# A change to a kernel

A Trainium2 kernel in raw Bass. Each change is traced through the code before it is run; then its result is given, and at the end why.

## The inputs

From the reference program:

~~~python
kernel_name = 'mk_metaformer_d1_conv_nchw2048_r4_f9501d'
_drawn_inputs = setup_inputs
def setup_inputs(seed: int=0):
    np.random.seed(seed)
    _w = jnp.asarray
    def _rec_inputs():
        import jax
        import jax.numpy as jnp
        _gk = jax.random.key(seed)
        x = -0.0003929 + 0.9999 * jax.random.normal(jax.random.fold_in(_gk, 1), (4, 512, 16, 32), jnp.float32)
        return x
    x = _rec_inputs()
    def _L0_conv_setup():
        import jax, jax.numpy as jnp
        import numpy as np
        B, L, H, D = (4, 512, 16, 32)
        KERNEL_SIZES = (3, 7, 15)
        C = H * D
        def _causal_dwconv(x_flat, w):
            k = w.shape[-1]
            return jax.lax.conv_general_dilated(x_flat, w, window_strides=(1,), padding=[(k - 1, 0)], dimension_numbers=('NCH', 'OIH', 'NCH'), feature_group_count=x_flat.shape[1])
        key = jax.random.key(seed)
        k0, k1, k2, k3, k4 = jax.random.split(key, 5)
        x = jax.random.normal(k0, (B, L, H, D), dtype=jnp.float32)
        w3 = jax.random.normal(k1, (C, 1, 3), dtype=jnp.float32) * 0.02
        w7 = jax.random.normal(k2, (C, 1, 7), dtype=jnp.float32) * 0.02
        w15 = jax.random.normal(k3, (C, 1, 15), dtype=jnp.float32) * 0.02
        bound = 1.0 / np.sqrt(3 * D)
        w_mix = jax.random.uniform(k4, (D, 3 * D), dtype=jnp.float32, minval=-bound, maxval=bound)
        return {'x': x, 'w3': w3, 'w7': w7, 'w15': w15, 'w_mix': w_mix}
    _L0_conv_all = _L0_conv_setup()
    _L0_conv_in = {k: v for k, v in _L0_conv_all.items() if k in ('w3', 'w7', 'w15', 'w_mix')}
    del _L0_conv_all
    def _L0_ffn_setup():
        import jax, jax.numpy as jnp
        import numpy as np
        NUM_EXPERTS = 8
        TOP_K = 2
        FFN_DIM = 512
        HIDDEN_DIM = 1024
        key = jax.random.key(seed)
        k0, k1, k2, k3, k4 = jax.random.split(key, 5)
        scale = 0.02
        return {'hidden_states': jax.random.normal(k0, (2, 256, FFN_DIM), dtype=jnp.float32), 'gate_w': jax.random.normal(k1, (NUM_EXPERTS, FFN_DIM), dtype=jnp.float32) * scale, 'w1': jax.random.normal(k2, (NUM_EXPERTS, FFN_DIM, HIDDEN_DIM), dtype=jnp.float32) * scale, 'w2': jax.random.normal(k3, (NUM_EXPERTS, HIDDEN_DIM, FFN_DIM), dtype=jnp.float32) * scale, 'w3': jax.random.normal(k4, (NUM_EXPERTS, FFN_DIM, HIDDEN_DIM), dtype=jnp.float32) * scale}
    _L0_ffn_all = _L0_ffn_setup()
    _L0_ffn_in = {k: v for k, v in _L0_ffn_all.items() if k in ('gate_w', 'w1', 'w2', 'w3')}
    del _L0_ffn_all
    return {'x': x, 'L0_conv_w3': _L0_conv_in['w3'], 'L0_conv_w7': _L0_conv_in['w7'], 'L0_conv_w15': _L0_conv_in['w15'], 'L0_conv_w_mix': _L0_conv_in['w_mix'], 'L0_ffn_gate_w': _L0_ffn_in['gate_w'], 'L0_ffn_w1': _L0_ffn_in['w1'], 'L0_ffn_w2': _L0_ffn_in['w2'], 'L0_ffn_w3': _L0_ffn_in['w3']}
def setup_inputs(seed=0):
    import zlib
    import numpy as np
    out = dict(_drawn_inputs(seed))
    spreads = {}
    factors = {'L0_conv_w3': 4.47, 'L0_conv_w7': 3.127}
    for name, (base, spread) in spreads.items():
        noise = np.random.default_rng([zlib.crc32(name.encode()), seed]).standard_normal(out[name].shape)
        drawn = base * np.exp(spread * noise) if base else spread * noise
        out[name] = jnp.asarray(drawn.astype(out[name].dtype))
    for name, factor in factors.items():
        out[name] = (out[name] * factor).astype(out[name].dtype)
    return out
~~~

## The kernel

This version passes the check below. Parts that the changes do not touch are left out, as marked.

~~~python
from contextlib import ExitStack
import concourse.bass as bass
from concourse import mybir
F32 = mybir.dt.float32
F32R = mybir.dt.float32r
I32 = mybir.dt.int32
ALU = mybir.AluOpType
ACT = mybir.ActivationFunctionType
AX_X = mybir.AxisListType.X
P = 128
NB = 4
L = 512
NQ = L // P
D = 32
NBLK = 16
TAPS = (3, 7, 15)
NS = len(TAPS)
LAGS = tuple(NQ * -(-(k + NQ - 1) // NQ) for k in TAPS)
TAP_AT = tuple(NBLK * sum(LAGS[n + 1:]) for n in range(NS))
PAD = max(LAGS) // NQ - 1
WB = 3
WC = 2 * LAGS[1] * D + LAGS[2] * D
XB = 4
NT = NBLK
E = 8
TILES = NT * 2 + E - 1
SLOT_TILES = 2 * -(-(TILES + 2) // 2)
UNITS = 6
TOKENS = NT * P
EPS_C = 1e-6
EPS_T = 1e-5
LONG = 5
STEPS = NS * LONG + NBLK - LONG
ORDER = (0, 1, 5, 2, 6, 3, 7, 4) + tuple(range(8, NT))
BATCHES = ((0, 8), (8, 12), (12, NT))
KB = 1024
RAW = (0, 8 * KB)
W_AT = 16 * KB
XT_AT = W_AT + 128 * KB
F_AT = XT_AT + 32 * KB
K_AT = F_AT + 16 * KB
HI_SLOT = (0, 1, 2, 3, 4, 14)
LO_SLOT = (5, 6, 7, 8, 13, 15)
RAW_SLOT = (9, 10, 11, 12)
HALO = NB * (PAD + P) * 4
def last_step(p):
    return NS * p + NS - 1 if p < LONG else p + 2 * LONG
def post_step(n):
    p = ORDER[n]
    return NS * LONG + p if p < LONG else last_step(p) + 1
def posts(t):
    return [n for n in range(NT) if post_step(n) == t]
def ended(t):
    return [p for p in range(NBLK) if last_step(p) == t]
def parts(t):
    if t < NS * LONG:
        order, head = (2 - t % NS,), NBLK - 1 - t // NS
    else:
        order, head = range(NS), NBLK - 1 - (t - 2 * LONG)
    return [(*divmod(NS * head + j, NBLK), j) for j in order]
def moment_bank(n):
    return 7 if n < BATCHES[0][1] and n % 2 else 4
def logit_bank(n):
    return 6 if BATCHES[1][0] <= n < BATCHES[1][1] else 5
def columns(t):
    return sum(LAGS[n] * D for n, _, _ in parts(t))
def metaformer(nc, xt, taps_d, mix_d, gate_d, units, out):
    with ExitStack() as ctx:
        def at(name, byte, shape, dt=F32):
            with ExitStack() as s:
                if byte:
                    s.enter_context(nc.sbuf_tensor(f"under_{name}", [P, byte // 4], F32))
                return s.enter_context(nc.sbuf_tensor(name, shape, dt))
        def sem(name):
            return ctx.enter_context(nc.semaphore(name))
        xn_dram = nc.dram_tensor("xn_rows", [TOKENS, L], F32, kind="Internal").ap()
        rows_of = [out[P * n:P * n + P, :].rearrange("(b d) (q i) -> (d q) b i", b=NB, q=NQ) for n in range(NT)]
        xn_of = [xn_dram[P * n:P * n + P, :].rearrange("(b d) (q i) -> (d q) b i", b=NB, q=NQ) for n in range(NT)]
        xs_hi = at("xs_hi", W_AT, [P, NBLK, NB, PAD + P], F32R)
        xs_lo = at("xs_lo", W_AT + 40 * KB, [P, NBLK, NB, PAD + P], F32R)
        small_at = W_AT + NBLK * HALO
        taps = at("taps", small_at, [P, NBLK * sum(LAGS)])
        mixT = at("mixT", small_at + 2560, [P, NS, D])
        xs = [at(f"xs{n}", small_at + 2944 + 2 * KB * n, [P, NB, P]) for n in range(2)]
        wc_at = W_AT + 40 * KB + NBLK * HALO
        wc = [at(f"wc{n}", wc_at + 4 * WC * n, [P, WC]) for n in range(WB)]
        wc_hi = [at(f"wc_hi{n}", wc_at + 4 * WC * (WB + n), [P, WC], F32R) for n in range(WB)]
        wc_lo = [at(f"wc_lo{n}", wc_at + 4 * WC * (2 * WB + n), [P, WC], F32R) for n in range(WB)]
        xnT = [at(f"xnT{n}", wc_at + 12 * WC * WB + 2 * KB * n, [P, NQ, P]) for n in range(2)]
        w_raw = ([at(f"w_raw{k}", RAW[k], [P, 4, 512]) for k in range(2)]
                 + [at(f"w_raw{2 + k}", W_AT + 8 * KB * s, [P, 4, 512]) for k, s in enumerate(RAW_SLOT)])
# ... lines 92 to 94 left out
        XT = [at(f"XT{r}", XT_AT + 2 * KB * r, [P, NB, P]) for r in range(NBLK)]
# ... lines 96 to 104 left out
        h = at("h", F_AT + 12 * KB, [P, 2, 512])
        xnb = [at(f"xnb{n}", F_AT + 2 * KB * n, [P, NB, P]) for n in range(XB)]
        h_at = F_AT + 12 * KB
        over = at("over", h_at, [P, E, 16])
# ... lines 109 to 114 left out
        def keep(name, shape, dt=F32):
            size = 4
            for n in shape[1:]:
                size *= n
            t = at(name, cursor[0], shape, dt)
            cursor[0] += -(-size // 32) * 32
            return t
        ident, below, ones, iota, sumq = (keep(n, [P, P]) for n in ("ident", "below", "ones", "iota", "sumq"))
        maskq = keep("maskq", [P, NQ])
        eps = keep("eps", [P, 2])
        thresholds = keep("thresholds", [P, 16])
        rank8 = keep("rank8", [P, E])
        earlier = keep("earlier", [P, E, E])
# ... lines 128 to 155 left out
        gate_lo = keep("gate_lo", [P, 2 * NT])
        bn6 = [keep(f"bn6_{n}", [P, NB, 6]) for n in range(4)]
        spread = [keep(f"spread{n}", [P, NB, NQ, 6]) for n in range(4)]
        mv = [keep(f"mv{n}", [P, NB, 2]) for n in range(6)]
        rs = [keep(f"rs{n}", [P, NB]) for n in range(6)]
        nb = [keep(f"nb{n}", [P, NB]) for n in range(6)]
        B = [ctx.enter_context(nc.psum_tensor(f"bank{n}", [P, 512], F32)) for n in range(8)]
        x_in = [sem(f"x_in{r}") for r in range(NBLK)]
# ... lines 164 to 170 left out
        wc_ready, wc_hi_out, wc_lo_out = sem("wc_ready"), sem("wc_hi_out"), sem("wc_lo_out")
        step_ps, resid = sem("step_ps"), sem("resid")
        t_spread, t_hop, t_var, t_sd, t_scale = (sem("t_spread"), sem("t_hop"), sem("t_var"), sem("t_sd"),
                                                 sem("t_scale"))
        xn_ready = sem("xn_ready")
        xn_st = [sem(f"xn_st{n}") for n in range(XB)]
        acc_st = [sem(f"acc_st{n}") for n in range(4)]
        spare_st = sem("spare_st")
        xnT_ps, xnT_out, logit_ps = sem("xnT_ps"), sem("xnT_out"), sem("logit_ps")
# ... lines 180 to 193 left out
        CONSTS = 8
        def high_half(eng, e, k):
            eng.wait_ge(raw_in[k], (e + 1) * 16)
            eng.activation(w_hi[k][:], w_raw[k][:], ACT.Copy).then_inc(hi_ready[k], 1)
        def low_half(eng, e, k):
            eng.wait_ge(hi_ready[k], e + 1)
            eng.tensor_tensor(w_lo[k][:], w_raw[k][:], w_hi[k][:], ALU.subtract).then_inc(lo_ready[k], 1)
        block = ctx.enter_context(nc.Block())
        @block.sync
        def _(sp):
            for r in range(NBLK):
                sp.dma_start(XT[r][:], xt[:, r, :, :]).then_inc(x_in[r], 16)
            def load_unit(e, k):
                sp.dma_start(w_raw[k][:], units[bass.ds(e, 1), k, :, :].rearrange("e p (c n) -> p (e c) n", c=4)
                             ).then_inc(raw_in[k], 16)
            for k in range(2):
                load_unit(0, k)
            def store_sum(p):
                sp.wait_ge(resid, p + 1)
                sp.dma_start(rows_of[ORDER.index(p)], XT[p][:]).then_inc(acc_st[p % 4], 16)
# ... lines 214 to 216 left out
            for t in range(NS * LONG, STEPS + 2):
                for p in ended(t - 1):
                    store_sum(p)
                for n in posts(t - 1):
                    sp.wait_ge(xn_ready, n + 1)
                    sp.dma_start(xn_of[n], xnb[n % XB][:]).then_inc(xn_st[n % XB], 16)
            sp.wait_ge(step_ps, STEPS)
            sp.wait_ge(wc_lo_out, STEPS)
            for k in range(2, UNITS):
                load_unit(0, k)
# ... lines 227 to 236 left out
        def _(pool):
            steps = [0]
            def then_next(ins):
                steps[0] += 1
                ins.then_inc(pool_step, 1)
                pool.wait_ge(pool_step, steps[0])
            groups = sumq[:].rearrange("p (d q) -> p d q", q=NQ)
            pool.memset(eps[:, 0:1], EPS_C)
            pool.memset(eps[:, 1:2], EPS_T)
            pool.memset(ones[:], 1.0).then_inc(consts, 1)
            then_next(pool.memset(ident[:], 0.0))
            pool.affine_select(out=ident[:], in_=ident[:], compare_op=ALU.not_equal, fill=1.0, base=0,
                               pattern=[[-1, P]], channel_multiplier=1).then_inc(consts, 1)
            pool.wait_ge(consts, 2)
            then_next(pool.affine_select(out=groups, in_=ones[:].rearrange("p (d q) -> p d q", q=NQ),
                                         compare_op=ALU.is_ge, fill=0.0, base=0,
                                         pattern=[[-NQ, D], [0, NQ]], channel_multiplier=1))
            pool.affine_select(out=groups, in_=groups, compare_op=ALU.is_ge, fill=0.0, base=NQ - 1,
                               pattern=[[NQ, D], [0, NQ]], channel_multiplier=-1).then_inc(consts, 1)
            def multiply_taps(t):
# ... lines 257 to 259 left out
                for n, blk, j in parts(t):
                    v, first = LAGS[n], TAP_AT[n] + LAGS[n] * blk
                    shape = [P, v // NQ, D, NQ]
                    ins = pool.tensor_tensor(
                        wc[t % WB][:, at_col:at_col + v * D].rearrange("p (a d q) -> p a d q", d=D, q=NQ),
                        taps[:, first:first + v].rearrange("p (a q) -> p a q", q=NQ).unsqueeze(2).broadcast_to(shape),
                        mixT[:, j, :].unsqueeze(1).unsqueeze(3).broadcast_to(shape), ALU.mult)
                    at_col += v * D
# ... lines 268 to 274 left out
            multiply_taps(2)
            pool.affine_select(out=below[:], in_=ones[:], compare_op=ALU.is_gt, fill=0.0, base=0,
                               pattern=[[1, P]], channel_multiplier=-1).then_inc(consts, 1)
            flat = dict(allow_small_or_imprecise_dtypes=True)
            pool.iota(iota[:], pattern=[[1, P]], base=0, channel_multiplier=0, **flat).then_inc(consts, 1)
            pool.iota(thresholds[:], pattern=[[P, 16]], base=0, channel_multiplier=0, **flat).then_inc(consts, 1)
# ... lines 281 to 283 left out
            pool.wait_ge(taps_in[1], 16)
            for t in range(WB, STEPS):
                multiply_taps(t)
            def gather(index):
                pool.indirect_dma_start(
                    out=xg[:].rearrange("p q i -> p (q i)"), out_offset=None, in_=xn_dram,
                    in_offset=bass.IndirectOffsetOnAxis(ap=index, axis=0)).then_inc(xg_in, 16)
            def pool_tile(t, t1, t2, following):
                last = pool.value_load(tile_last[0:1, bass.ds(t, 1)], min_val=0, max_val=1)
                def next_expert(k):
                    with pool.If_ne(last.val, 0):
                        low_half(pool, following, k)
                next_expert(1)
                pool.wait_ge(xg_ps, t2)
                pool.wait_ge(src_ready, 1)
                pool.tensor_copy(gather_at[:], src_i[:, bass.ds(t2, 1)]).then_inc(gather_index, 1)
                pool.wait_ge(xn_st[XB - 1], 16 * NT // XB)
                pool.wait_ge(gather_index, t2)
                gather(gather_at[:, 0:1])
# ... lines 303 to 307 left out
                pool.indirect_dma_start(
                    out=out, out_offset=bass.IndirectOffsetOnAxis(ap=add_at[:, 0:1], axis=0),
                    in_=y[:], in_offset=None, compute_op=ALU.add).then_inc(y_st, 16)
            for n in range(XB):
                pool.wait_ge(xn_st[n], 16 * NT // XB)
            for n in range(4):
                pool.wait_ge(acc_st[n], 16 * NBLK // 4)
# ... lines 315 to 328 left out
        def _(act):
# ... lines 330 to 334 left out
            def wc_high(t):
                cols = slice(0, columns(t))
                act.wait_ge(wc_ready, t + 1)
                if t >= WB:
                    act.wait_ge(step_ps, t - WB + 1)
                act.activation(wc_hi[t % WB][:, cols], wc[t % WB][:, cols], ACT.Copy).then_inc(wc_hi_out, 1)
            def x_deviation(r):
                act.wait_ge(x_var, r + 1)
                act.wait_ge(consts, 1)
                act.activation(rs[4 + r % 2][:], mv[4 + r % 2][:, :, 1], ACT.Sqrt, bias=eps[:, 0:1], scale=1.0).then_inc(x_sd, 1)
            def x_normal(r):
                act.wait_ge(x_scale, r + 1)
                if r >= 2:
                    act.wait_ge(x_lo_out, r - 1)
                for b in range(NB):
                    ins = act.activation(xs[r % 2][:, b, :], XT[r][:, b, :], ACT.Identity,
                                         bias=nb[4 + r % 2][:, b:b + 1], scale=rs[4 + r % 2][:, b:b + 1])
                ins.then_inc(x_norm, 1)
                act.wait_ge(x_norm, r + 1)
                act.wait_ge(pads, 1)
                act.activation(xs_hi[:, r, :, PAD:], xs[r % 2][:], ACT.Copy).then_inc(x_hi_out, 1)
            def token_turned(n):
                act.wait_ge(xnT_ps, n + 1)
                if n >= 2:
                    act.wait_ge(logit_ps, n - 1)
                act.activation(xnT[n % 2][:].rearrange("p q (b d) -> p b d q", d=D),
                               B[2 + n % 2][:].rearrange("p (b d q) -> p b d q", d=D, q=NQ),
                               ACT.Copy).then_inc(xnT_out, 1)
            def deviation(n):
                act.wait_ge(t_var, n + 1)
                act.activation(rs[n % 4][:], mv[n % 4][:, :, 1], ACT.Sqrt, bias=eps[:, 1:2], scale=1.0).then_inc(t_sd, 1)
            def normal(n):
                act.wait_ge(t_scale, n + 1)
                if n >= XB:
                    act.wait_ge(xn_st[n % XB], 16 * (n // XB))
                    act.wait_ge(xnT_ps, n - XB + 1)
                for b in range(NB):
                    ins = act.activation(xnb[n % XB][:, b, :], XT[ORDER[n]][:, b, :], ACT.Identity,
                                         bias=nb[n % 4][:, b:b + 1], scale=rs[n % 4][:, b:b + 1])
                ins.then_inc(xn_ready, 1)
            wc_high(0)
            x_deviation(0)
            x_normal(0)
            wc_high(1)
            for t in range(STEPS + 3):
                if t + 1 < NBLK:
                    x_deviation(t + 1)
                    x_normal(t + 1)
                for n in posts(t - 2):
                    token_turned(n)
                for n in posts(t - 1):
                    deviation(n)
                for n in posts(t - 1):
                    normal(n)
                if t + 2 < STEPS:
                    wc_high(t + 2)
                for k, freed in ((0, 22), (1, 24)):
                    if t == freed + 1:
                        act.wait_ge(step_ps, freed)
                        high_half(act, 0, k)
            for k in range(2, UNITS):
                high_half(act, 0, k)
            act.wait_ge(ex_in, 1)
            act.activation(ex[:], ex[:], ACT.Exp).then_inc(ex_out, 1)
            act.wait_ge(xg_ps, 1)
            act.activation(xT_hi[:], B[6][:].rearrange("p (q i) -> p q i", i=P), ACT.Copy).then_inc(xT_hi_out, 1)
            def act_tile(t, following):
                last = act.value_load(tile_last[0:1, bass.ds(t, 1)], min_val=0, max_val=1)
                def next_expert(*ks):
                    with act.If_ne(last.val, 0):
                        for k in ks:
                            act.wait_ge(unit_done, t * UNITS + (k + 1))
                            high_half(act, following, k)
                def silu(j):
                    act.wait_ge(unit_done, t * UNITS + (2 * j + 1))
                    act.activation(h[:, j, :], B[2 * j][:], ACT.Silu).then_inc(silu_out, 1)
                def hi(j):
                    act.wait_ge(hT_ps, t * 2 + (j + 1))
                    act.activation(hT_hi[:, j, :, :], B[4 + j][:].rearrange("p (c n) -> p c n", n=P),
                                   ACT.Copy).then_inc(hT_hi_out, 1)
                silu(0)
                next_expert(0, 1)
# ... lines 417 to 420 left out
                act.activation(xT_hi[:], B[6][:].rearrange("p (q i) -> p q i", i=P),
                               ACT.Copy).then_inc(xT_hi_out, 1)
                hi(1)
                next_expert(3, 4)
                act.wait_ge(unit_done, t * UNITS + UNITS)
                if isinstance(t, int):
                    act.wait_ge(gate_ready, 1)
                else:
                    act.wait_ge(y_st, t * 16)
                act.activation(y[:].rearrange("p (q i) -> p q i", i=P), B[7][:].rearrange("p (i q) -> p q i", q=NQ),
                               ACT.Copy, scale=slot_gate[:, bass.ds(t, 1)]).then_inc(y_out, 1)
                next_expert(5)
            act.wait_ge(tables_ready, 1)
# ... lines 434 to 440 left out
        def _(pe):
            def x_moments(r):
                pe.wait_ge(x_spread, r + 1)
                pe.matmul(B[6 + r % 2][:, 0:NB * NQ * 6], sumq[:], spread[r % 2][:].rearrange("p b q s -> p (b q s)"),
                          start=True, stop=True).then_inc(x_hop, 1)
            def t_moments(n):
                pe.wait_ge(t_spread, n + 1)
                pe.matmul(B[moment_bank(n)][:, 0:NB * NQ * 6], sumq[:],
                          spread[2 + n % 2][:].rearrange("p b q s -> p (b q s)"),
                          start=True, stop=True).then_inc(t_hop, 1)
            def conv(t, between):
                pe.wait_ge(x_lo_out, min(t + 1, NBLK))
                pe.wait_ge(wc_lo_out, t + 1)
                p = t // NS if t < NS * LONG else t - 2 * LONG
                opens, closes = t >= NS * LONG or t % NS == 0, last_step(p) == t
                if opens and p >= 2:
                    pe.wait_ge(resid, p - 1)
                out_bank = B[p % 2][:].rearrange("p (b i) -> p b i", i=P)
                at_col = 0
                for m, (n, blk, _) in enumerate(parts(t)):
                    if m == 1:
                        between()
                    count, r = LAGS[n] // NQ, NBLK - 1 - blk
                    for a in range(count):
                        cols, at_x = slice(at_col, at_col + P), slice(PAD - a, PAD - a + P)
                        first = opens and m == 0 and a == 0
                        final = closes and m == len(parts(t)) - 1 and a == count - 1
                        pe.matmul(out_bank, wc_hi[t % WB][:, cols], xs_hi[:, r, :, at_x], start=first, stop=False)
                        pe.matmul(out_bank, wc_hi[t % WB][:, cols], xs_lo[:, r, :, at_x], start=False, stop=False)
                        ins = pe.matmul(out_bank, wc_lo[t % WB][:, cols], xs_hi[:, r, :, at_x], start=False, stop=final)
                        at_col += P
                ins.then_inc(step_ps, 1)
            def turn(n):
                pe.wait_ge(xn_ready, n + 1)
                if n >= 2:
                    pe.wait_ge(xnT_out, n - 1)
                for b in range(NB):
                    ins = pe.transpose(B[2 + n % 2][:, P * b:P * b + P], xnb[n % XB][:, b, :], ident[:])
                ins.then_inc(xnT_ps, 1)
            def logit(n):
                pe.wait_ge(xnT_out, n + 1)
                for q in range(NQ):
                    ins = pe.matmul(B[logit_bank(n)][:, E * n:E * n + E], xnT[n % 2][:, q, :], gateT[:, q, :],
                                    start=(q == 0), stop=(q == NQ - 1))
                ins.then_inc(logit_ps, 1)
            def count(g):
                pe.wait_ge(mask_ready, g + 1)
                first, stop = BATCHES[g]
                for at_col, weights in ((0, below), (P, ones)):
                    for j in range(2):
                        ins = pe.matmul(B[7][:, at_col + E * first:at_col + E * stop], weights[:],
                                        masks[:, first:stop, j, :], start=(j == 0), stop=(j == 1))
                ins.then_inc(count_ps, 1)
            pe.wait_ge(consts, 3)
            x_moments(0)
            x_moments(1)
            pe.wait_ge(pads, 2)
            for t in range(STEPS + 3):
                if t == NS * LONG:
                    pe.wait_ge(consts, CONSTS)
                    pe.wait_ge(gate_in, 16)
                if t + 2 < NBLK:
                    x_moments(t + 2)
                for n in posts(t - 3):
                    logit(n)
                for n in posts(t - 1):
                    t_moments(n)
                for g, (_, stop) in enumerate(BATCHES):
                    if t == post_step(stop - 1) + 4:
                        count(g)
                def turns():
                    for n in posts(t - 2):
                        turn(n)
                if t >= STEPS or len(parts(t)) == 1:
                    turns()
                if t < STEPS:
                    conv(t, turns)
            logit(NT - 1)
            count(len(BATCHES) - 1)
            for a in range(2 * NT):
                if a % NT == 0:
                    pe.wait_ge(slots_hot, a // NT + 1)
                ins = pe.matmul(B[7][:, 0:SLOT_TILES], row_hot[:, a, :], hot_token[:, a, :],
                                start=(a == 0), stop=(a == 2 * NT - 1))
            ins.then_inc(slot_ps, 1)
            def slot_weights():
                pe.wait_ge(gates_hot, 1)
                for a in range(2 * NT):
                    ins = pe.matmul(B[5][:, 0:2 * SLOT_TILES], row_hot[:, a, :],
                                    hot_gate[:, a, :, :].rearrange("p v t -> p (v t)"),
                                    start=(a == 0), stop=(a == 2 * NT - 1))
                ins.then_inc(gate_ps, 1)
            def turn_tokens(n):
                pe.wait_ge(xg_in, n * 16)
                for q in range(NQ):
                    ins = pe.transpose(B[6][:, P * q:P * q + P], xg[:, q, :], ident[:])
                ins.then_inc(xg_ps, 1)
            def product(bank, stat_hi, stat_lo, k, c, start, stop):
                hi, lo = w_hi[k][:, c, :], w_lo[k][:, c, :]
                pe.matmul(B[bank][:], stat_hi, hi, start=start, stop=False)
                pe.matmul(B[bank][:], stat_hi, lo, start=False, stop=False)
                return pe.matmul(B[bank][:], stat_lo, hi, start=False, stop=stop)
            def pe_tile(t, split):
                def up(k):
                    pe.wait_ge(lo_ready[k], split)
                    for c in range(4):
                        ins = product(k, xT_hi[:, c, :], xT_lo[:, c, :], k, c, c == 0, c == 3)
                    ins.then_inc(unit_done, 1)
                def turn_h(j):
                    pe.wait_ge(h_out, t * 2 + (j + 1))
                    for c in range(4):
                        ins = pe.transpose(B[4 + j][:, P * c:P * c + P], h[:, j, P * c:P * c + P], ident[:])
                    ins.then_inc(hT_ps, 1)
                def down(j, chunks):
                    for c in chunks:
                        ins = product(7, hT_hi[:, j, c, :], hT_lo[:, j, c, :], 4 + j, c,
                                      j == 0 and c == 0, j == 1 and c == 3)
                    return ins
                pe.wait_ge(xT_lo_out, t + 1)
                up(0)
                up(1)
                if isinstance(t, int):
                    slot_weights()
                up(2)
                turn_h(0)
                up(3)
                turn_tokens(t + 2)
                pe.wait_ge(lo_ready[4], split)
                pe.wait_ge(hT_lo_out, t * 2 + 1)
                if not isinstance(t, int):
                    pe.wait_ge(y_out, t)
                down(0, (0,))
                turn_h(1)
                down(0, (1, 2, 3)).then_inc(unit_done, 1)
                pe.wait_ge(lo_ready[5], split)
                pe.wait_ge(hT_lo_out, t * 2 + 2)
                down(1, range(4)).then_inc(unit_done, 1)
            turn_tokens(1)
            pe_tile(0, 1)
            pe.wait_ge(tables_ready, 1)
            with pe.Fori(1, TILES) as t:
                split = pe.value_load(tile_expert[0:1, bass.ds(t, 1)], min_val=0, max_val=E)
                with pe.If_ne(split.val, 0):
                    pe_tile(t, split)
        @block.vector
        def _(dve):
            steps = [0]
            def then_next(ins):
                steps[0] += 1
                ins.then_inc(dve_step, 1)
                dve.wait_ge(dve_step, steps[0])
            def spread_moments(rows, slot):
                for b in range(NB):
                    ins = dve.bn_stats(bn6[slot][:, b, :], rows[:, b, :])
                then_next(ins)
                shape = [P, NB, NQ, 6]
                return dve.tensor_tensor(spread[slot][:], bn6[slot][:].unsqueeze(2).broadcast_to(shape),
                                         maskq[:].unsqueeze(1).unsqueeze(3).broadcast_to(shape), ALU.mult)
            def join_moments(bank, out_slot):
                for b in range(NB):
                    ins = dve.bn_aggr(mv[out_slot][:, b, :], B[bank][:, NQ * 6 * b:NQ * 6 * (b + 1)])
                return ins
            def scale_of(slot):
                then_next(dve.reciprocal(rs[slot][:], rs[slot][:]))
                return dve.scalar_tensor_tensor(out=nb[slot][:], in0=mv[slot][:, :, 0], scalar=-1.0, in1=rs[slot][:],
                                                op0=ALU.mult, op1=ALU.mult)
            def x_stats(r):
                dve.wait_ge(x_in[r], 16)
                if r >= 2:
                    dve.wait_ge(x_hop, r - 1)
                spread_moments(XT[r], r % 2).then_inc(x_spread, 1)
            def x_join(r):
                dve.wait_ge(x_hop, r + 1)
                join_moments(6 + r % 2, 4 + r % 2).then_inc(x_var, 1)
            def x_scales(r):
                dve.wait_ge(x_sd, r + 1)
                scale_of(4 + r % 2).then_inc(x_scale, 1)
            def x_low(r):
                dve.wait_ge(x_hi_out, r + 1)
                dve.wait_ge(pads, 2)
                dve.tensor_tensor(xs_lo[:, r, :, PAD:], xs[r % 2][:], xs_hi[:, r, :, PAD:], ALU.subtract).then_inc(x_lo_out, 1)
            def wc_low(t):
                cols = slice(0, columns(t))
                dve.wait_ge(wc_hi_out, t + 1)
                dve.tensor_tensor(wc_lo[t % WB][:, cols], wc[t % WB][:, cols], wc_hi[t % WB][:, cols],
                                  ALU.subtract).then_inc(wc_lo_out, 1)
            def add_conv(p):
                dve.wait_ge(step_ps, last_step(p) + 1)
                ins = dve.tensor_tensor(XT[p][:], B[p % 2][:].rearrange("p (b i) -> p b i", i=P), XT[p][:], ALU.add)
                ins.then_inc(resid, 1)
            def t_stats(n):
                dve.wait_ge(resid, ORDER[n] + 1)
                if n >= 2:
                    dve.wait_ge(t_hop, n - 1)
                spread_moments(XT[ORDER[n]], 2 + n % 2).then_inc(t_spread, 1)
            def t_join(n):
                dve.wait_ge(t_hop, n + 1)
                join_moments(moment_bank(n), n % 4).then_inc(t_var, 1)
            def t_scales(n):
                dve.wait_ge(t_sd, n + 1)
                scale_of(n % 4).then_inc(t_scale, 1)
            def pick_first(values, biggest, mask):
                shape = [P, values.shape[1], E]
                chosen, number = sel[:, 0:shape[1], :], pick[:, 0:shape[1]]
                ranks = rank8[:].unsqueeze(1).broadcast_to(shape)
                then_next(dve.tensor_tensor(chosen, values, biggest.unsqueeze(2).broadcast_to(shape), ALU.is_equal))
                then_next(dve.tensor_tensor(chosen, chosen, ranks, ALU.mult))
                then_next(dve.tensor_reduce(number, chosen, AX_X, ALU.max))
                return dve.tensor_tensor(mask, ranks, number.unsqueeze(2).broadcast_to(shape), ALU.is_equal)
            def mask_batch(g):
                first, stop = BATCHES[g]
                tiles, n = slice(first, stop), stop - first
                lg, top = logits[:, tiles, :], top1[:, tiles]
                dve.wait_ge(logit_ps, stop)
                then_next(dve.tensor_copy(lg, B[logit_bank(first)][:, E * first:E * stop].rearrange("p (t e) -> p t e", e=E)))
                then_next(dve.tensor_reduce(top, lg, AX_X, ALU.max))
                then_next(pick_first(lg, top, masks[:, tiles, 0, :]))
                then_next(dve.scalar_tensor_tensor(out=rest[:, 0:n, :], in0=masks[:, tiles, 0, :], scalar=-3.0e38, in1=lg,
                                                   op0=ALU.mult, op1=ALU.add))
                then_next(dve.tensor_reduce(top2[:, 0:n], rest[:, 0:n, :], AX_X, ALU.max))
                pick_first(rest[:, 0:n, :], top2[:, 0:n], masks[:, tiles, 1, :]).then_inc(mask_ready, 1)
            def rank_batch(g):
                first, stop = BATCHES[g]
                tiles, pairs, n = slice(first, stop), slice(2 * first, 2 * stop), stop - first
                dve.wait_ge(count_ps, g + 1)
                then_next(dve.tensor_copy(counts[:, :, tiles, :], B[7][:, 0:2 * P].rearrange(
                    "p (v t e) -> p v t e", v=2, e=E)[:, :, tiles, :]))
                for m in range(first, stop):
                    then_next(dve.tensor_tensor(running[:, m + 1, :], running[:, m, :], counts[:, 1, m, :], ALU.add))
                then_next(dve.tensor_tensor(base[:, tiles, :], counts[:, 0, tiles, :], running[:, tiles, :], ALU.add))
                shape = [P, n, 2, E]
                then_next(dve.tensor_tensor(picked[:, tiles, :, :], masks[:, tiles, :, :],
                                            base[:, tiles, :].unsqueeze(2).broadcast_to(shape), ALU.mult))
                then_next(dve.tensor_reduce(rank[:, pairs], picked[:, tiles, :, :].rearrange("p t j e -> p (t j) e"),
                                            AX_X, ALU.add))
                then_next(dve.tensor_copy(rank_i[:, 2, pairs], rank[:, pairs]))
                dve.tensor_scalar(rank_i[:, 0, pairs], rank_i[:, 2, pairs], 7, None, ALU.arith_shift_right)
                then_next(dve.tensor_scalar(rank_i[:, 1, pairs], rank_i[:, 2, pairs], P - 1, None, ALU.bitwise_and))
                then_next(dve.tensor_copy(rank_f[:, :, pairs], rank_i[:, 0:2, pairs]))
            def hot_rows(g):
                first, stop = BATCHES[g]
                pairs, n = slice(2 * first, 2 * stop), 2 * (stop - first)
                for p in range(first // 2, stop // 2):
                    dve.wait_ge(acc_st[p % 4], 16 * (p // 4 + 1))
                dve.wait_ge(spare_st, 16)
                return dve.tensor_tensor(row_hot[:, pairs, :], iota[:].unsqueeze(1).broadcast_to([P, n, P]),
                                         rank_f[:, 1, pairs].unsqueeze(2).broadcast_to([P, n, P]), ALU.is_equal)
            dve.wait_ge(consts, 2)
            then_next(dve.tensor_reduce(maskq[:], ident[:].rearrange("p (d q) -> p q d", q=NQ), AX_X, ALU.add))
            dve.memset(running[:, 0, :], 0.0)
            x_stats(0)
            x_stats(1)
            x_join(0)
            x_scales(0)
            for t in range(NS * LONG):
                x_join(t + 1)
                if t + 2 < NBLK:
                    x_stats(t + 2)
                x_scales(t + 1)
                wc_low(t)
                x_low(t)
                for p in ended(t - 2):
                    if p < LONG - 1:
                        add_conv(p)
            x_low(NBLK - 1)
            wc_low(NS * LONG)
            dve.wait_ge(consts, CONSTS)
            then_next(dve.tensor_tensor(earlier[:], rank8[:].unsqueeze(1).broadcast_to([P, E, E]),
                                        rank8[:].unsqueeze(2).broadcast_to([P, E, E]), ALU.is_gt))
            for t in range(NS * LONG, STEPS + 2):
                for p in ended(t - 1):
                    add_conv(p)
                for n in posts(t - 1):
                    t_join(n)
                for n in posts(t):
                    t_stats(n)
                for n in posts(t - 1):
                    t_scales(n)
                if t + 1 < STEPS:
                    wc_low(t + 1)
                for g, (_, stop) in enumerate(BATCHES[:-1]):
                    if t == post_step(stop - 1) + 3:
                        mask_batch(g)
                    if t == post_step(stop - 1) + 4:
                        rank_batch(g)
                        hot_rows(g)
                if t == 24:
                    low_half(dve, 0, 0)
            mask_batch(len(BATCHES) - 1)
            rank_batch(len(BATCHES) - 1)
            hot_rows(len(BATCHES) - 1)
            cnt = running[:, NT, :]
            then_next(dve.tensor_tensor(over[:], cnt.unsqueeze(2).broadcast_to([P, E, 16]),
                                        thresholds[:].unsqueeze(1).broadcast_to([P, E, 16]), ALU.is_gt))
            then_next(dve.tensor_reduce(ntile[:], over[:], AX_X, ALU.add))
            then_next(dve.tensor_scalar(ntile[:], ntile[:], 1.0, None, ALU.max))
            then_next(dve.tensor_tensor(upto[:], earlier[:], ntile[:].unsqueeze(1).broadcast_to([P, E, E]), ALU.mult))
            then_next(dve.tensor_reduce(start_t[:], upto[:], AX_X, ALU.add))
            then_next(dve.tensor_tensor(picked[:], masks[:], start_t[:].unsqueeze(1).unsqueeze(1)
                                        .broadcast_to([P, NT, 2, E]), ALU.mult))
            then_next(dve.tensor_reduce(tile_f[:], picked[:].rearrange("p t j e -> p (t j) e"), AX_X, ALU.add))
            then_next(dve.tensor_tensor(tile_f[:], tile_f[:], rank_f[:, 0, :], ALU.add))
            for p in range(8, NBLK):
                dve.wait_ge(acc_st[p % 4], 16 * (p // 4 + 1))
            for k in range(2):
                tiles, pairs = slice(8 * k, 8 * k + 8), slice(NT * k, NT * k + NT)
                shape = [P, NT, SLOT_TILES]
                then_next(dve.tensor_tensor(hot[:, pairs, :], iota[:, 0:SLOT_TILES].unsqueeze(1).broadcast_to(shape),
                                            tile_f[:, pairs].unsqueeze(2).broadcast_to(shape), ALU.is_equal))
                shape = [P, NT // 2, 2, SLOT_TILES]
                dve.tensor_tensor(hot_token[:, pairs, :].rearrange("p (t j) s -> p t j s", j=2),
                                  hot[:, pairs, :].rearrange("p (t j) s -> p t j s", j=2),
                                  tokid[:, tiles].unsqueeze(2).unsqueeze(3).broadcast_to(shape),
                                  ALU.mult).then_inc(slots_hot, 1)
            then_next(dve.tensor_tensor(end[:], start_t[:], ntile[:], ALU.add))
            then_next(dve.tensor_tensor(passed[0:1], iota[0:1, 0:SLOT_TILES].unsqueeze(2).broadcast_to([1, SLOT_TILES, E]),
                                        end[0:1, :].unsqueeze(1).broadcast_to([1, SLOT_TILES, E]), ALU.is_ge))
            expert, live, following = (te[0:1, k, :] for k in range(3))
            then_next(dve.tensor_reduce(expert, passed[0:1], AX_X, ALU.add))
            low_half(dve, 0, 1)
            dve.wait_ge(slot_ps, 1)
            dve.tensor_scalar(src_i[:], B[7][:, 0:SLOT_TILES], 1.0, 0.0, ALU.subtract, ALU.max).then_inc(src_ready, 1)
# ... lines 763 to 773 left out
            def xT_rest(n):
                dve.wait_ge(xT_hi_out, n)
                dve.tensor_tensor(xT_lo[:], B[6][:].rearrange("p (q i) -> p q i", i=P), xT_hi[:],
                                  ALU.subtract).then_inc(xT_lo_out, 1)
# ... lines 778 to 798 left out
            def dve_tile(t, following):
                last = dve.value_load(tile_last[0:1, bass.ds(t, 1)], min_val=0, max_val=1)
                def next_expert(*ks):
                    with dve.If_ne(last.val, 0):
                        for k in ks:
                            low_half(dve, following, k)
                def gate_up(j):
                    dve.wait_ge(silu_out, t * 2 + (j + 1))
                    dve.wait_ge(unit_done, t * UNITS + (2 * j + 2))
                    dve.tensor_tensor(h[:, j, :], B[2 * j + 1][:], h[:, j, :], ALU.mult).then_inc(h_out, 1)
                def rest_of_hT(j):
                    dve.wait_ge(hT_hi_out, t * 2 + (j + 1))
                    dve.tensor_tensor(hT_lo[:, j, :, :], B[4 + j][:].rearrange("p (c n) -> p c n", n=P),
                                      hT_hi[:, j, :, :], ALU.subtract).then_inc(hT_lo_out, 1)
# ... lines 813 to 818 left out
                next_expert(2, 3, 4, 5)
            for k in range(2, UNITS):
                low_half(dve, 0, k)
            dve.wait_ge(gate_ps, 1)
            then_next(dve.tensor_copy(slot_gate[:], B[5][:, SLOT_TILES:2 * SLOT_TILES]))
# ... lines 824 to 830 left out
def kernel(**inputs):
# ... lines 832 to 835 left out
    def unit(k):
        if k < 4:
            w = _np.asarray(inputs[("L0_ffn_w1", "L0_ffn_w3")[k % 2]])
            half = w[:, :, 512 * (k // 2):512 * (k // 2) + 512]
            return half.reshape(E, P, NQ * 512)
        half = _np.asarray(inputs["L0_ffn_w2"])[:, 512 * (k - 4):512 * (k - 4) + 512, :]
        return half.reshape(E, NQ, P, 512).transpose(0, 2, 1, 3).reshape(E, P, NQ * 512)
    def lagged(n, name):
        w, k = _np.asarray(inputs[name])[:, 0, :].reshape(NBLK, D, -1).transpose(1, 0, 2), TAPS[n]
        out = _np.zeros((D, NQ, NBLK, LAGS[n]), w.dtype)
        for p in range(NQ):
            out[:, p, :, p:p + k] = w[:, :, ::-1]
        return out.reshape(P, NBLK * LAGS[n])
    x = _np.asarray(inputs["x"])
    laid = {
        "x": x.reshape(NB, P, NQ, NBLK, D).transpose(4, 2, 3, 0, 1)[:, :, ::-1].reshape(P, NBLK, NB, P),
        "taps": _np.concatenate([lagged(n, f"L0_conv_w{TAPS[n]}") for n in (2, 1, 0)], axis=1),
        "mix": _np.repeat(_np.asarray(inputs["L0_conv_w_mix"]).reshape(D, NS, D).transpose(2, 1, 0), NQ, axis=0),
        "gate": _np.asarray(inputs["L0_ffn_gate_w"]).reshape(E, P, NQ).transpose(1, 2, 0),
        "units": _np.stack([unit(k) for k in range(UNITS)], axis=1),
    }
    nc = _bacc.Bacc("TRN2", target_bir_lowering=False, num_devices=1)
    arrays, args = {}, []
    for name, value in laid.items():
        a = _np.ascontiguousarray(value)
        arrays[f"in_{name}"] = a
        args.append(nc.dram_tensor(f"in_{name}", a.shape, _mybir.dt.from_np(a.dtype), kind="ExternalInput").ap())
    args.append(nc.dram_tensor("out_x", (TOKENS + P, L), F32, kind="ExternalOutput").ap())
# ... lines 864 to 871 left out
~~~

## The check

Each version is built for the chip and then run in the instruction-level simulator with its race detector on. The run must end, and the outputs must be finite and agree with the reference within bounds. A version can fail by a data race, a semaphore race, a deadlock, NaN or inf, wrong values, a read of memory that it has not written, or a refusal by the build. The simulator fills memory that was never written with NaN and refuses most reads of bytes that still belong to an earlier tile. The race detector takes semaphore waits and drains, with what follows from them, as order. Queue order serves between TensorE's matmuls and transposes, except in the row-tile case below; on another engine it does not order a compute instruction's write after an earlier compute instruction's read, whatever the distance. It also counts as data races, when nothing orders them, two engines on one PSUM bank and 32-partition quadrant, reads included; two matmuls from different row tiles of one tiling mode into one bank and quadrant; and two Pool instructions in which different Q7 cores both read or both write the same 16 partitions, the cores being counted from each operand's start partition. A wait on an engine's compute instruction covers its earlier compute instructions. Most reads of SBUF or PSUM bytes last written under another tensor's name are refused, padding included.

## Change 1, to the kernel above

~~~diff
--- before.py
+++ after.py
@@ -32,7 +32,7 @@
 LONG = 5
 STEPS = NS * LONG + NBLK - LONG
 ORDER = (0, 1, 5, 2, 6, 3, 7, 4) + tuple(range(8, NT))
-BATCHES = ((0, 8), (8, 12), (12, NT))
+BATCHES = ((0, 8), (8, 11), (11, NT))
 KB = 1024
 RAW = (0, 8 * KB)
 W_AT = 16 * KB
@@ -59,6 +59,8 @@
         order, head = range(NS), NBLK - 1 - (t - 2 * LONG)
     return [(*divmod(NS * head + j, NBLK), j) for j in order]
 def moment_bank(n):
+    if n == NT - 1:
+        return 6
     return 7 if n < BATCHES[0][1] and n % 2 else 4
 def logit_bank(n):
     return 6 if BATCHES[1][0] <= n < BATCHES[1][1] else 5
@@ -357,9 +359,7 @@
                 act.wait_ge(xnT_ps, n + 1)
                 if n >= 2:
                     act.wait_ge(logit_ps, n - 1)
-                act.activation(xnT[n % 2][:].rearrange("p q (b d) -> p b d q", d=D),
-                               B[2 + n % 2][:].rearrange("p (b d q) -> p b d q", d=D, q=NQ),
-                               ACT.Copy).then_inc(xnT_out, 1)
+                act.activation(xnT[n % 2][:].rearrange("p q i -> p (q i)"), B[2 + n % 2][:], ACT.Copy).then_inc(xnT_out, 1)
             def deviation(n):
                 act.wait_ge(t_var, n + 1)
                 act.activation(rs[n % 4][:], mv[n % 4][:, :, 1], ACT.Sqrt, bias=eps[:, 1:2], scale=1.0).then_inc(t_sd, 1)
@@ -388,11 +388,10 @@
                     normal(n)
                 if t + 2 < STEPS:
                     wc_high(t + 2)
-                for k, freed in ((0, 22), (1, 24)):
-                    if t == freed + 1:
-                        act.wait_ge(step_ps, freed)
-                        high_half(act, 0, k)
-            for k in range(2, UNITS):
+                if t == 23:
+                    act.wait_ge(step_ps, 22)
+                    high_half(act, 0, 0)
+            for k in range(1, UNITS):
                 high_half(act, 0, k)
             act.wait_ge(ex_in, 1)
             act.activation(ex[:], ex[:], ACT.Exp).then_inc(ex_out, 1)
@@ -474,8 +473,9 @@
                 pe.wait_ge(xn_ready, n + 1)
                 if n >= 2:
                     pe.wait_ge(xnT_out, n - 1)
+                turned = B[2 + n % 2][:].rearrange("p (q b d) -> p b d q", q=NQ, b=NB)
                 for b in range(NB):
-                    ins = pe.transpose(B[2 + n % 2][:, P * b:P * b + P], xnb[n % XB][:, b, :], ident[:])
+                    ins = pe.transpose(turned[:, b, :, :], xnb[n % XB][:, b, :], ident[:])
                 ins.then_inc(xnT_ps, 1)
             def logit(n):
                 pe.wait_ge(xnT_out, n + 1)
@@ -495,16 +495,25 @@
             x_moments(0)
             x_moments(1)
             pe.wait_ge(pads, 2)
+            def warm(times):
+                for _ in range(times):
+                    pe.matmul(B[0][:, 0:P], ident[:], ones[:], start=True, stop=True)
             for t in range(STEPS + 3):
+                if t == STEPS + 1:
+                    warm(4)
                 if t == NS * LONG:
                     pe.wait_ge(consts, CONSTS)
                     pe.wait_ge(gate_in, 16)
                 if t + 2 < NBLK:
                     x_moments(t + 2)
+                if t >= STEPS:
+                    for n in posts(t - 1):
+                        t_moments(n)
                 for n in posts(t - 3):
                     logit(n)
-                for n in posts(t - 1):
-                    t_moments(n)
+                if t < STEPS:
+                    for n in posts(t - 1):
+                        t_moments(n)
                 for g, (_, stop) in enumerate(BATCHES):
                     if t == post_step(stop - 1) + 4:
                         count(g)
@@ -515,9 +524,14 @@
                     turns()
                 if t < STEPS:
                     conv(t, turns)
+            warm(2)
             logit(NT - 1)
+            warm(10)
             count(len(BATCHES) - 1)
+            warm(25)
             for a in range(2 * NT):
+                if a == NT:
+                    warm(5)
                 if a % NT == 0:
                     pe.wait_ge(slots_hot, a // NT + 1)
                 ins = pe.matmul(B[7][:, 0:SLOT_TILES], row_hot[:, a, :], hot_token[:, a, :],
@@ -575,7 +589,9 @@
                 pe.wait_ge(lo_ready[5], split)
                 pe.wait_ge(hT_lo_out, t * 2 + 2)
                 down(1, range(4)).then_inc(unit_done, 1)
+            warm(18)
             turn_tokens(1)
+            warm(4)
             pe_tile(0, 1)
             pe.wait_ge(tables_ready, 1)
             with pe.Fori(1, TILES) as t:
@@ -680,7 +696,7 @@
             def hot_rows(g):
                 first, stop = BATCHES[g]
                 pairs, n = slice(2 * first, 2 * stop), 2 * (stop - first)
-                for p in range(first // 2, stop // 2):
+                for p in range(first // 2, -(-stop // 2)):
                     dve.wait_ge(acc_st[p % 4], 16 * (p // 4 + 1))
                 dve.wait_ge(spare_st, 16)
                 return dve.tensor_tensor(row_hot[:, pairs, :], iota[:].unsqueeze(1).broadcast_to([P, n, P]),
@@ -710,10 +726,14 @@
             for t in range(NS * LONG, STEPS + 2):
                 for p in ended(t - 1):
                     add_conv(p)
+                if t >= STEPS:
+                    for n in posts(t):
+                        t_stats(n)
                 for n in posts(t - 1):
                     t_join(n)
-                for n in posts(t):
-                    t_stats(n)
+                if t < STEPS:
+                    for n in posts(t):
+                        t_stats(n)
                 for n in posts(t - 1):
                     t_scales(n)
                 if t + 1 < STEPS:
@@ -724,11 +744,9 @@
                     if t == post_step(stop - 1) + 4:
                         rank_batch(g)
                         hot_rows(g)
-                if t == 24:
-                    low_half(dve, 0, 0)
+            low_half(dve, 0, 0)
             mask_batch(len(BATCHES) - 1)
             rank_batch(len(BATCHES) - 1)
-            hot_rows(len(BATCHES) - 1)
             cnt = running[:, NT, :]
             then_next(dve.tensor_tensor(over[:], cnt.unsqueeze(2).broadcast_to([P, E, 16]),
                                         thresholds[:].unsqueeze(1).broadcast_to([P, E, 16]), ALU.is_gt))
@@ -743,6 +761,8 @@
             for p in range(8, NBLK):
                 dve.wait_ge(acc_st[p % 4], 16 * (p // 4 + 1))
             for k in range(2):
+                if k == 1:
+                    hot_rows(len(BATCHES) - 1)
                 tiles, pairs = slice(8 * k, 8 * k + 8), slice(NT * k, NT * k + NT)
                 shape = [P, NT, SLOT_TILES]
                 then_next(dve.tensor_tensor(hot[:, pairs, :], iota[:, 0:SLOT_TILES].unsqueeze(1).broadcast_to(shape),
~~~

### Trace

1. The hunks, in the diff's order.
 - `BATCHES` becomes (0,8), (8,11), (11,16). This moves logit(11) from bank 6 to bank 5 and shifts the mask, rank and count times.
 - `moment_bank(15)` becomes 6.
 - `token_turned` copies bank 2 or 3 flat into xnT.
 - ACT's `high_half` for k=1 moves after the loop and loses `wait_ge(step_ps, 24)`.
 - `turn` writes its PSUM output strided.
 - `warm` adds matmuls into bank 0, columns 0:128, at several points.
 - PE at t>=26 issues t_moments before logit.
 - `hot_rows` rounds its acc_st range up.
 - DVE at t>=26 runs t_stats before t_join.
 - DVE's `low_half(dve, 0, 0)` moves after the loop.
 - `hot_rows(2)` moves between the two slot halves.

2. Constants. STEPS = 15+11 = 26. `post_step` gives n=7→19, 8→19, 9→20, 10→21, 11→22, 12→23, 13→24, 14→25, 15→26. Mask 0 falls at DVE t=22 and rank 0 at t=23. Mask 1 now falls at t=24 and rank 1 at t=25. `count(1)` falls at PE t=25. Batch 2 runs after the loops, because 26+4=30 is beyond PE's last t=28.

3. Does logit(11) in bank 5 overtake mask_batch(0)'s read of that bank? logit(11) is at PE t=25. PE's conv(24) came first and waits `wc_lo_out` 25, which wc_low(24) raises at DVE t=23. That follows the bank-5 `tensor_copy`, held by `then_next` at t=22. The read is ordered before the write. Each logit group has 8 columns of its own and closes before the next opens. A `start` clears bits and not data (the Trainium skill's PSUM page), so earlier logits survive.

4. Do the new batch times deadlock? mask_batch(1) at DVE t=24 waits `logit_ps` 11, and logit(10) is near the head of PE t=24, ahead of conv(24). `count(1)` at PE t=25 waits mask_ready 2, which needs nothing later from PE. DVE t=25 first needs t_hop 14, and t_moments(13) precedes count(1) in PE's order. t_scales(13) needs ACT's deviation(13). ACT first does token_turned(12), which needs turn(12) inside conv(25); conv(25) needs resid 14 (add_conv(13), DVE t=24) and wc_lo_out 26 (also t=24). No cycle forms. count(1) overwrites nothing unread: rank_batch(0) read bank 7 at DVE t=23, before mask_ready 2.

5. Bank 6 for n=15: who still uses it? Logits 8..10 lie there and mask_batch(1) copies them at DVE t=24. t_moments(15) at PE t=27 waits t_spread 16, raised by t_stats(15) at DVE t=26. The copy is therefore ordered first. The next writer, turn_tokens(1), follows logit(15) on PE, whose wait reaches back through xnT_out, xn_ready, t_scale and t_var to t_join(15)'s read.

6. The DVE swap at t=26. t_stats(15) uses bn6[3] and spread[3], last used by n=13, and waits t_hop 14, which t_moments(13) raises. That closes both write-after-read cases, since t_moments(13) itself waited on the instruction that read bn6. t_join(14) then reads bank 4 while t_moments(15) may be writing bank 6, so the banks are separate. t_moments(14), at PE t=26, writes bank 4 after waiting t_spread 15, which DVE raised after t_join(13)'s read at t=25. At t=26 PE issues t_moments(14) before logit(12), which only brings t_join(14)'s input forward.

7. Does the strided transpose keep the values? `"p (q b d) -> p b d q"` indexed by b gives [128, 32, 4] with steps 1 and 128. Transposed column j = 4d+q lands at 128q+32b+d. The flat copy puts that at xnT[q][32b+d]. The old pair wrote 128b+4d+q and the copy moved it to the same place. Coverage over b, d and q is all 512 columns of one bank. The skill's two-slot rule on stepped transposes concerns 1- and 2-byte elements only; these are fp32. The output has three dims beside a two-dim input. `count` already pairs a flat output with a 3-D moving operand for matmul; whether `transpose` itself tests shape is not printed, which leaves a small doubt.

8. ACT's lost wait: w_hi[1] sits in slot 1, over xs_hi blocks of 2112 bytes each. Can PE still be reading them? Before the moved call, token_turned(15) at ACT t=28 waits xnT_ps 16, raised by turn(15) at PE t=28, after conv(25). TensorE matmuls complete in program order, and that wait covers all convolution reads. It is stronger than step_ps 24. k=0 keeps its wait of 22 at t=23.

9. low_half(0,0) later: it waits hi_ready[0], which ACT raised after step_ps 22, and PE's up(0) waits `lo_ready[0]`. Nothing between needs it. low_half(0,1) waits hi_ready[1], raised after ACT's loop, and ACT waits for nothing DVE does after that point first. The order is free of a cycle.

10. warm in bank 0. The last convolution there is p=14, in conv(24). Its reader add_conv(14) runs at DVE t=25. The first warm is PE t=27, and t_moments(14) at PE t=26 has waited t_spread 15, raised by t_stats(14), which follows add_conv(14) and waits resid 15. That closes the bank conflict. conv(25), p=15, uses bank 1. Inside the slot group the five warm matmuls touch bank 0 while the open group lives in bank 7, so no bits of it are cleared. up(0) later starts bank 0 afresh on PE, and `silu(0)` waits unit_done. The operands ident and ones are fp32 Pool constants, covered by consts 3.

11. hot_rows. At 4 pairs per 2 KiB tile of XT, if row_hot lies on XT from its start (its declaration is left out), pairs 16:22 reach into XT[5]. The range 4..5 comes from the rounding; batch 2, pairs 22:32, waits 5..7. PE's first half reads pairs 0:16, written by hot_rows(0), after slots_hot 1. The second half waits slots_hot 2. hot_rows(2) has no increment of its own, but the k=1 `hot` instruction after it has `then_next`, and a wait on that covers earlier DVE instructions. The second increment therefore follows the row_hot write. rank_f was finished by `then_next` in rank_batch(2).

12. Batch widths: n=5 at most 8, the width that batch 0 already uses in rest, top2, sel and pick. Count columns 88:128 and 216:256 are within the 256 that rank_batch reads.

13. Weighing. Lines left out in DVE's tail and in act_tile and dve_tile are not altered by the diff. No fault was met. The riskiest new access is t_moments(15) into bank 6, closed by `pe.wait_ge(t_spread, n + 1)` behind mask_batch(1); the next is warm in bank 0, closed by the same wait for n=14. The forecast is a pass, with residual doubt on the builder's view of the strided transpose output.

Verdict before the run: it passes the check (chance of passing: 88 in 100).

### Result

The version passed the check. It also gave the right result on a Trainium2 chip.

## Why change 1 passed

A near version failed with a data race:

~~~text
PsumBankConflict: PSUM bank conflict (core 0): PE WRITE(bank4) and the earlier DVE READ(bank4) both use PSUM bank 4, partitions 0-31, and nothing orders them: the earlier instruction is DVE instruction #458 and engine PE is only synchronized with DVE instructions through #454.
Prior Instruction I-3021 : DVE BNStatsAggregate out=[dt.float32@mv2_set+6:[[8, 128], [1, 2]]] in=[dt.float32@bank4_set+72:[[512, 128], [1, 24]]]  update:S[t_var]++1
[cut]
~~~

From that version to this one:

~~~diff
--- before.py
+++ after.py
@@ -60,4 +60,6 @@
     return [(*divmod(NS * head + j, NBLK), j) for j in order]
 def moment_bank(n):
+    if n == NT - 1:
+        return 6
     return 7 if n < BATCHES[0][1] and n % 2 else 4
 def logit_bank(n):
~~~

The tight place is the moment exchange at the end. From `if t >= STEPS:` DVE issues `t_stats(15)` before `t_join(14)`. PE's `t_moments(15)` waits only for `t_spread` 16, which `t_stats(15)` raises, so nothing orders it after the `bn_aggr` reads of `t_join(14)`. In the order before the change, the join came first and the same wait covered it.

What holds now is `if n == NT - 1: return 6`: the late read is in bank 4 and the new write in bank 6. Bank 6 is free because `mask_batch(1)` copies its logits at t=24, ahead of `t_stats(15)`.

The near version lacks those two lines, so `moment_bank(15)` gives 4. The message names the reader: `mv2`, offset +6, bank 4 from +72, 24 values, `S[t_var]++1`. That is the fourth `bn_aggr` of a join with n % 4 = 2, here n = 14. PE was synchronized through #454, likely the spread multiply of `t_stats(15)`, and NB = 4 joins end at #458. The PE writer is not printed, but `t_moments(15)` is the only PE write whose bank the two lines change.

The rule, that two engines on one bank and quadrant need an order, reads included, is in the message and in the Trainium skill's PSUM page.

The trace in hindsight. The forecast was right. Steps 5 and 6 decided it: bank 6 is free for n=15, and `t_join(14)` in bank 4 may run beside `t_moments(15)`. The near run shows that overlap is unordered.

One step is false. Step 4 says "DVE t=25 first needs t_hop 14"; `add_conv(14)` comes first and waits for `step_ps` 25, which conv(24) raises. The conclusion of no cycle stands.

Step 8 (the place of `w_hi[1]`) and step 11 (`row_hot` over XT) rested on left-out declarations. The pass settles step 7's doubt: the builder accepts the strided transpose output. The chip's right result was a run of its own.

To carry over. When a statistics step is moved ahead of the previous tile's read of a PSUM bank, check whether the semaphore that releases the next matmul still comes after that read; if not, the matmul needs an order after the read, such as a wait that covers it, or another bank or quadrant that is already free.
